# A change to a kernel

A Trainium2 kernel in raw Bass. Each change is traced through the code before it is run; then its result is given, and at the end why.

## The inputs

From the reference program:

~~~python
kernel_name = 'mk_seq_preln_d1_jaxref_r4_8b9ab8'
~~~

The reference program's inputs, by name, type and shape:

~~~text
L0_attn_x: float32 [2, 1024, 512]
L0_attn_Wq: float32 [512, 64]
L0_attn_Wk: float32 [512, 64]
L0_attn_Wv: float32 [512, 128]
L0_attn_Wo: float32 [128, 512]
L0_attn_Wb: float32 [512, 64]
L0_attn_bb: float32 [64]
L0_attn_Wd: float32 [512, 64]
L0_attn_bd: float32 [64]
L0_ffn_w1: float32 [1408, 512]
L0_ffn_w2: float32 [1408, 512]
L0_ffn_w3: float32 [512, 1408]
~~~

## The kernel

This version passes the check below. Parts that the changes do not touch are left out, as marked.

~~~python
import concourse.bass as bass
from concourse import mybir
from contextlib import ExitStack
class Steps:
    def __init__(self):
        self.n = 0
    def next(self):
        self.n += 1
        return self.n
def build_gated_delta_ternary_ffn(nc, x, Wq, Wk, Wv, Wo, Wb, bb, Wd, bd, w1, w2, w3, out):
    f32, f16, u32 = mybir.dt.float32, mybir.dt.float16, mybir.dt.uint32
    ALU, ACT, AX = mybir.AluOpType, mybir.ActivationFunctionType, mybir.AxisListType
    B, T, D = x.shape
    K, V, H = Wq.shape[1], Wv.shape[1], w1.shape[0]
    P = 128
    C = T // P
    DT, HT = D // P, H // P
# ... lines 18 to 23 left out
    WN = HT * D
# ... lines 25 to 28 left out
    HP = 2 * P
    HS, HS_LAST = 64.0, 16.0
    JD = (HT - 1) // 2
    ROUND = 1.5 * 2.0 ** 23
    QS = 3
    assert B == 2 and 2 * K == P and V == P and DT == 4 and XS * D ** 0.5 < 65504 and XS_FAST * (8 * D) ** 0.5 < 65504 and HS * D < 65504 and 4 * HS_LAST * D < 65504
# ... lines 35 to 39 left out
    with ctx:
# ... lines 41 to 46 left out
        x_sb = sb("x_sb", [P, B, C, D])
# ... lines 48 to 50 left out
        w12T, w3T = sb("w12T", [P, 2 * DT, H], f16), sb("w3T", [P, HT, D], f16)
# ... lines 52 to 62 left out
        xsum = x_wide[:, 0:4 * HP].rearrange("p (n d) -> p n d", n=4)
        xn2_flat = x_wide[:, 4 * HP:8 * HP]
# ... lines 65 to 87 left out
        S = sb("S", [P, V])
        oT = sb("oT", [P, B, P])
        hid = w_nat[:, 0:WN].bitcast(f16).rearrange("p (j s n) -> p s j n", s=2, j=HT)
        T_END = XT + 3 * H + 3 * HP
        XS_AT = {1: (T_END + 8 * P, T_END + 8 * P + XT), 2: (0, T_END + 8 * P + XT + 6 * HP),
# ... lines 93 to 104 left out
        w3T_flat = w3T[:, :, :].rearrange("p a n -> p (a n)").bitcast(f32)
        w_proj16 = w_proj[:, :, :, :].rearrange("p a t n -> p (a t n)").bitcast(f16)
        flat_N = [w_proj16[:, n * 6 * HP:(n + 1) * 6 * HP] for n in range(2)]
# ... lines 108 to 115 left out
        u2_kept = nat[1][:, 3 * H:3 * H + 2 * HP].rearrange("p (s n) -> p s n", s=2)
        u3_kept = nat[1][:, 3 * H + 2 * HP:3 * H + 3 * HP]
        scratch_front = [Scratch(w3T_flat[:, 8 * P * n:8 * P * (n + 1)]) for n in range(2)]
        scratch_late = [Scratch(w_nat[:, WN + at:WN + at + 8 * P]) for at in (XS_AT[2][1], T_END)]
        bank = [pb(f"ffn{n}") for n in range(3)]
# ... lines 121 to 145 left out
        ABS = (slice(0, 2), slice(2, 3))
# ... lines 147 to 170 left out
        dx_done, dy_done, dv_done, dz_done = sem("dx_done"), sem("dy_done"), sem("dv_done"), sem("dz_done")
        x_read, z_read = sem("x_read"), sem("z_read")
        down_done, y_ready, y_stored = sem("down_done"), sem("y_ready"), sem("y_stored")
# ... lines 174 to 191 left out
        def half(b):
            return slice(b * K, (b + 1) * K)
# ... lines 194 to 206 left out
        def scratch(c):
            return (scratch_front if c < GATED else scratch_late)[c % 2]
# ... lines 209 to 264 left out
        def tile(c, b):
            return x_sb[:, b, c, :]
# ... lines 267 to 274 left out
        def xT_S(g):
            at = WN + XS_AT[g][0]
            return w_nat[:, at:at + 4 * 2 * HP].bitcast(f16).rearrange("p (n s t m) -> p n s t m", n=4, s=2, t=2)
        def xT_N(g):
            at = WN + XS_AT[g][1]
            return w_nat[:, at:at + 3 * 2 * HP].bitcast(f16).rearrange("p (n s t m) -> p n s t m", n=3, s=2, t=2)
        def A11(b):
            return xn2(b)[:, 0:HP]
        def A12(b):
            return xn2(b)[:, HP:D]
# ... lines 285 to 288 left out
        def sums_in(c):
            return 16 * len([k for k in range(c + 1) if is_fast(k)])
        def scale_of(c):
            return XS_FAST if is_fast(c) else XS
        def fast_n(g, u):
            return FAST.index(g) * HT + u
        def bank_a(u):
            return (bank[2], pd)[u % 2]
        def bank_c(u):
            return bank[u % 2]
        def hs(g):
            return HS_LAST if g == G - 1 else HS
        keep_at = ([xs[:, b, :, :].rearrange("p s d -> p (s d)").bitcast(f32) for b in range(B)]
                   + [w_nat[:, WN + at:WN + at + 512] for at in (XS_AT[2][1] + 640, XS_AT[2][1] + 640 + 512, T_END)])
        dsum = [f[:, 0:JD * HP].rearrange("p (j n) -> p j n", j=JD)
                for f in (x_all[:, :, :, :].rearrange("p a b d -> p (a b d)"),
                          x_all[:, :, :, :].rearrange("p a b d -> p (a b d)")[:, JD * HP:2 * JD * HP],
                          X[:, :, :].rearrange("p l n -> p (l n)"),
                          w_proj[:, :, :, :].rearrange("p a t n -> p (a t n)"))]
        dsplit = store[:, :, :].rearrange("p c n -> p (c n)").bitcast(f16)[:, 0:8 * JD * HP].rearrange(
            "p (n s j m) -> p n s j m", n=4, s=2, j=JD)
        DT1, DT2, DT3, DT4 = (w_nat[:, WN + at:WN + at + JD * P].bitcast(f16).rearrange("p (j n) -> p j n", j=JD)
                              for at in (0, JD * P, 2 * JD * P, XS_AT[2][1]))
        d_left, d_right = slice(0, HP), slice(HP, D)
        d_rows, d_rest = slice(0, JD), slice(JD, 2 * JD)
        def hid_f32(g, u):
            return keep_at[u] if g == G - 1 and u < JD else hid32[:, u % 2, :]
        def d_bank(name, t):
            return {"x": pab[0][:, t * HP:(t + 1) * HP], "y": pab[1][:, t * HP:(t + 1) * HP],
                    "v": pco[0][:, t * HP:(t + 1) * HP], "z": (pco[1], bank[0])[t][:, 0:HP]}[name]
        def d_tokens(b, t):
            return slice(b * HP + t * P, b * HP + (t + 1) * P)
        def down_bank(g, n):
            if g in FAST:
                return (pd, bank[1], bank[0], pd, bank[2])[n]
            return bank[(2 * HT + n) % 3]
        def hid_at(g, part, j, m):
            at = (m % 2 * 2 + m // 2 if g in FAST else m) * P
            return hid[:, part, j, at:at + P]
        def tiles(ap):
            return ap.rearrange("p (t n) -> p t n", t=DT)
        carried = Steps()
        def carry_wait():
            n = carried.next()
            nc.vector.memset(idle[:, n - 1:n], 0.0)
        block = ctx.enter_context(nc.Block())
        @block.sync
        def _(sp_):
            def load_x(c):
                for b in range(B):
                    sp_.dma_start(x_sb[:, b, c, :], x_v[:, b, c, :]
                                  ).then_inc(xb_in[c][b], 16)
            def load_w(n, h):
                if n < 2:
                    at = slice(0, 6) if h == 0 else slice(6, HT)
                    sp_.dma_start(nat[n].rearrange("p (j c) -> p j c", j=HT)[:, at, :], wn_v[n][:, at, :]
                                  ).then_inc(w_in[n][h], 16)
                else:
                    at = slice(2 * h, 2 * h + 2)
                    sp_.dma_start(nat[2].rearrange("p (t r) -> p t r", t=DT)[:, at, :], w3_v[:, at, :]
                                  ).then_inc(w_in[n][h], 16)
            load_x(0)
            for dst, w in ((wqk[:, :, 0:K], Wq), (wqk[:, :, K:2 * K], Wk), (wbd[:, :, 0:K], Wb),
                           (wbd[:, :, K:2 * K], Wd)):
                sp_.dma_start(dst, w.rearrange("(t p) k -> p t k", p=P)).then_inc(weights_in, 16)
            load_x(1)
            load_x(2)
            sp_.dma_start(wv[:, :, :], Wv.rearrange("(t p) k -> p t k", p=P)).then_inc(wv_in, 16)
# ... lines 357 to 363 left out
            sp_.dma_start(wo[:, :], Wo).then_inc(wo_in, 16)
# ... lines 365 to 368 left out
            def turn_x(c):
                if is_fast(c):
                    cols = slice(c % 2 * P, (c % 2 + 1) * P)
                    sp_.wait_ge(xlo1_ready, c + 1)
                    sp_.dma_start_transpose(xT_N(c // 2)[:, :, :, :, cols].rearrange("p n s t m -> p (n s t) m"),
                                            flat_N[c % 2]).then_inc(xT_in, 16)
                    sp_.wait_ge(xlo0_ready, c + 1)
                    sp_.dma_start_transpose(xT_S(c // 2)[:, :, :, :, cols].rearrange("p n s t m -> p (n s t) m"),
                                            flat_S[c % 2]).then_inc(xS_in, 16)
                    return
                for b in range(B):
                    sp_.wait_ge((xlo0_ready, xlo1_ready)[b], c + 1)
                    sp_.dma_start_transpose(xT_tile(c, b), halves(c)[:, b, :, :].rearrange("p s n -> p (s n)")
                                            ).then_inc(xT_in, 16)
            def store_half(b, cols, tiles):
                sp_.dma_start(out_v[:, b, tiles, cols], x_sb[:, b, tiles, cols]).then_inc(y_stored, 16)
            def store_blocks(g):
                sp_.wait_ge(y_ready, g * DT + 1)
                store_half(0, d_left, slice(2 * g, 2 * g + 2))
                sp_.wait_ge(x_read, 3)
                store_half(1, d_left, slice(2 * g, 2 * g + 2))
                sp_.wait_ge(y_ready, g * DT + 2)
                store_half(0, d_right, slice(2 * g, 2 * g + 1))
                sp_.wait_ge(y_ready, g * DT + 3)
                store_half(1, d_right, slice(2 * g, 2 * g + 2))
                sp_.wait_ge(y_ready, g * DT + 4)
                store_half(0, d_right, slice(2 * g + 1, 2 * g + 2))
            def turn_w12(j):
                sp_.wait_ge(quantised12, j + 1)
                sp_.dma_start_transpose(w12T[:, :, j * P:(j + 1) * P],
                                        q12[:, j % QS, :, :].rearrange("p a n -> p (a n)")
                                        ).then_inc(w12_in[j % QS], 16)
            def turn_w3(j):
                sp_.wait_ge(quantised3, j + 1)
                if j == 0:
                    sp_.wait_ge(stored, GATED)
                sp_.dma_start_transpose(w3T[:, j, :].rearrange("p (t n) -> p t n", t=DT), q3[:, j % QS, :]
                                        ).then_inc(w3_in[j % QS], 16)
            def store_y(g, m):
                sp_.wait_ge(y_ready, 4 * g + m + 1)
                sp_.dma_start(out_v[:, m % 2, 2 * g + m // 2, :],
                              x_sb[:, m % 2, 2 * g + m // 2, :]).then_inc(y_stored, 16)
            turn_x(0)
            turn_w12(0)
            turn_x(1)
            for j in range(1, W12_FRONT):
                turn_w12(j)
            for g in range(G):
                for u in range(UNITS):
                    if g == 0:
                        for j in W12_AT.get(u, ()):
# ... lines 420 to 427 left out
            sp_.wait_ge(y_stored, 16 * (4 * G + 1))
        @block.gpsimd
        def _(pool):
# ... lines 431 to 451 left out
            def rstd(c, n, mv, rs, scale, after=None):
                var = mv[:, c, :, 1]
                link(nc.gpsimd.tensor_tensor(ve[:, n, :], var, rconst[:, 0, :], ALU.add))
                link(nc.gpsimd.tensor_tensor(rs0[:, n, :], ve[:, n, :], rconst[:, 1, :], ALU.pow))
                link(nc.gpsimd.tensor_tensor(rs1[:, n, 0, :], rs0[:, n, :], rs0[:, n, :], ALU.mult))
                link(nc.gpsimd.tensor_tensor(rs1[:, n, 1, :], rs1[:, n, 0, :], ve[:, n, :], ALU.mult))
                link(nc.gpsimd.tensor_scalar(rs1[:, n, 0, :], rs1[:, n, 1, :], -0.5 * scale, 1.5 * scale,
                                             ALU.mult, ALU.add))
                return nc.gpsimd.tensor_tensor(rs[:, c, :], rs1[:, n, 0, :], rs0[:, n, :], ALU.mult)
            def norm(c):
                pool.wait_ge(stats_ready, steady(c) + 1)
                link(rstd(c, c, mv, rs, 1.0))
                nc.gpsimd.tensor_scalar(shift[:, c:c + 1], mv[:, c, 0, 0:1], rs[:, c, 0:1], -1.0,
                                        ALU.mult, ALU.mult).then_inc(rstd_ready, 1)
            def gates(c):
                s = scratch(c)
                pool.wait_ge(z_copied, c + 1)
                pool.wait_ge(bias_in, 64)
                nc.gpsimd.tensor_scalar(s.z_pos, kept(c, 2, 3), bias[:, 1:2], 0.0, ALU.add, ALU.max)
                pool.wait_ge(z_ready, c + 1)
                pool.wait_ge(u_ready, c + 1)
                link(nc.gpsimd.tensor_tensor(s.sp[:, 0, :], s.u_1, s.e_d, ALU.subtract))
                link(nc.gpsimd.tensor_tensor(s.sp[:, 1, :], s.z_pos, s.z_ln, ALU.add))
                link(nc.gpsimd.tensor_tensor(s.sp[:, 1, :], s.sp[:, 1, :], s.sp[:, 0, :], ALU.subtract))
                link(nc.gpsimd.tensor_tensor(kept(c, 2, 3), s.sp[:, 1, :], kept(c, 1, 2), ALU.mult))
                pool.wait_ge(beta_ready, c + 1)
                nc.gpsimd.tensor_tensor(kept(c, 1, 2), kept(c, 0, 1), kept(c, 3, 4),
                                        ALU.mult).then_inc(stored, 1)
            def fetch(c):
# ... lines 481 to 483 left out
                for l in range(NL):
                    t = (kept(c, 3, 4) if l == 0 else tot_of(c, l)).rearrange("p (n two) -> p n two", two=2)
                    m = factors(c, l).rearrange("p (a n two) -> p a n two", a=2, two=2)
                    prod = nc.gpsimd.tensor_tensor(tot_of(c, l + 1), t[:, :, 0], t[:, :, 1], ALU.mult)
# ... lines 488 to 494 left out
                nc.gpsimd.tensor_tensor(own[:, c % 2, :], kept(c, 0, 1), Gk(c, 0), ALU.mult).then_inc(own_ready, 1)
            def round12(j):
                for n in range(2):
                    at = nat[n][:, j * D:(j + 1) * D]
                    done = nc.gpsimd.tensor_scalar(at, at, inv[:, n:n + 1], ROUND, ALU.mult, ALU.add)
                done.then_inc(pool_rounded12, 1)
            def round3(k):
                t, h = k % DT, k // DT
                at = nat[2][:, t * H + R3_CUT[h]:t * H + R3_CUT[h + 1]]
                nc.gpsimd.tensor_scalar(at, at, inv[:, 2:3], ROUND, ALU.mult, ALU.add).then_inc(pool_rounded3, 1)
# ... lines 505 to 533 left out
            def sums0(c):
# ... lines 535 to 539 left out
                link(nc.gpsimd.tensor_tensor(xsum[:, 0, :], A11(1), A12(1), ALU.add))
# ... lines 541 to 543 left out
            def hidden_b(g, u):
                n = fast_n(g, u)
                pool.wait_ge(hi_ready, g * HT + u - 1)
                pool.wait_ge(lo_ready, g * HT + u - 1)
                pool.wait_ge(sig_b_ready, n + 1)
                pool.wait_ge(up_b_ready, n + 1)
                if g == G - 1 and u > JD + 1:
                    pool.wait_ge(d24_ready, u - JD - 1)
                nc.gpsimd.tensor_tensor(hid_f32(g, u)[:, HP:2 * HP], sig[:, u % 2, HP:2 * HP], up[:, u % 2, HP:2 * HP],
                                        ALU.mult).then_inc(pool_hid, 1)
            def hidden_a(g, u):
                n = fast_n(g, u)
                pool.wait_ge(sig_a_ready, n + 1)
                pool.wait_ge(up_a_ready, n + 1)
                nc.gpsimd.tensor_tensor(hid_f32(g, u)[:, 0:HP], sig[:, u % 2, 0:HP], up[:, u % 2, 0:HP],
                                        ALU.mult).then_inc(pool_hid, 1)
                if g == G - 1 and u < JD:
                    pool.wait_ge(pool_hid, 2 * n + 2)
                    nc.gpsimd.tensor_tensor(dsum[2][:, u, :], hid_f32(g, u)[:, 0:HP], hid_f32(g, u)[:, HP:2 * HP],
                                            ALU.subtract).then_inc(d3_ready, 1)
            make_masks(range(3, NL))
            make_masks(range(0, 3))
            norm(2)
            gates(0)
            fetch(0)
            gates(1)
            norm(4)
            fetch(1)
            norm(5)
            norm(6)
            norm2(0)
            norm(7)
            xlo(0)
            xlo(1)
            gates(2)
            fetch(2)
            gates(3)
            for u in range(UNITS):
                for s, c in POOL_AT.get((0, u), ()):
                    if s != "fetch" or c == 3:
                        attn(s, c)
                if u == 3:
                    pool.wait_ge(steps_done, 2)
                    for j in R12_POOL:
                        round12(j)
                    for k in R3_POOL:
                        round3(k)
            gates(4)
            fetch(4)
            gates(5)
            fetch(5)
            for g in FAST:
                for k in range(HT + 2):
                    if k > 1:
                        hidden_a(g, k - 2)
                    if (g, k) == (FAST[0], 2):
                        gates(6)
# ... lines 601 to 607 left out
                if g == 1:
                    gates(7)
        @block.scalar
        def _(act):
# ... lines 612 to 655 left out
            def exps(c):
                s = scratch(c)
# ... lines 658 to 664 left out
            def absum(i):
                n, q = i // QU, i % QU
                act.wait_ge(w_in[n][q // 2], 16)
                k = ABS_ACT.index(i)
                if k > 1:
                    act.wait_ge(abs_done, k - 1)
                nc.scalar.activation(abs_out[k % 2], tiles(nat[n][:, q * SL:(q + 1) * SL]), ACT.Abs,
                                     accum_out=abs_part[:, n, q:q + 1]).then_inc(abs_done, 1)
# ... lines 673 to 692 left out
            def attn(s, c):
# ... lines 694 to 702 left out
                if s == "xhiN":
                    act.wait_ge(xT_in, tokens_in(c - 2))
                    act.wait_ge(xn2_ready, B * c + 2)
                    nc.scalar.activation(split_N[c % 2][:, :, 0, :],
                                         xn2_flat[:, HP:4 * HP].rearrange("p (n d) -> p n d", n=3), ACT.Copy
# ... lines 708 to 749 left out
            absum(3)
            attn("gt", 0)
            apply(4)
            absum(4)
# ... lines 754 to 757 left out
            absum(2)
            attn("gt", 1)
            absum(5)
            vcopy(3)
            absum(6)
# ... lines 763 to 766 left out
            absum(7)
            vcopy(4)
            absum(8)
# ... lines 770 to 783 left out
            absum(9)
            sign12(2)
            def group(g):
                for u in range(UNITS):
# ... lines 788 to 793 left out
                    if 1 <= u <= HT:
# ... lines 795 to 797 left out
                        nc.scalar.activation(hid[:, 0, u - 1, :], hid32[:, (u - 1) % 2, :],
# ... lines 799 to 812 left out
            def seed(g, u):
# ... lines 814 to 817 left out
                else:
                    act.wait_ge(y_ready, g * DT - 1 + u)
                nc.scalar.activation(bank_c(u)[:, 0:HP], bank_a(u)[:, 0:HP], ACT.Copy).then_inc(seeded, 1)
            def keep_u2(g, u):
# ... lines 822 to 825 left out
                nc.scalar.activation(u2_kept[:, u % 2, :], bank_a(u)[:, 0:HP], ACT.Copy, scale=hs(g) / XS_FAST
                                     ).then_inc(u2_ready, 1)
            def keep_u3(g, u):
# ... lines 829 to 832 left out
                nc.scalar.activation(u3_kept[:, :], bank_a(u)[:, 0:HP], ACT.Copy, scale=hs(g) / XS_FAST
                                     ).then_inc(u3_ready, 1)
            def sigmoid_a(g, u):
# ... lines 836 to 839 left out
                nc.scalar.activation(sig[:, u % 2, 0:HP], bank_c(u)[:, 0:HP], ACT.Sigmoid,
                                     scale=1.0 / XS_FAST).then_inc(sig_a_ready, 1)
            def sigmoid_b(g, u):
# ... lines 843 to 846 left out
                nc.scalar.activation(sig[:, u % 2, HP:2 * HP], bank_a(u)[:, 0:HP], ACT.Sigmoid,
                                     scale=1.0 / XS_FAST).then_inc(sig_b_ready, 1)
            def hidden_hi(g, u):
# ... lines 850 to 852 left out
                nc.scalar.activation(hid[:, 0, u, :], hid_f32(g, u), ACT.Copy).then_inc(hi_ready, 1)
            def down_hi_early():
                act.wait_ge(d24_ready, JD)
                nc.scalar.activation(dsplit[:, 1, 0, :, :], dsum[1], ACT.Copy).then_inc(dhi_ready, 1)
                nc.scalar.activation(dsplit[:, 0, 0, :, :], dsum[0], ACT.Copy).then_inc(dhi_ready, 1)
            def down_hi_late():
                act.wait_ge(d3_ready, JD)
                nc.scalar.activation(dsplit[:, 2, 0, :, :], dsum[2], ACT.Copy).then_inc(dhi_ready, 1)
                nc.scalar.activation(dsplit[:, 3, 0, :, :], dsum[3], ACT.Copy).then_inc(dhi_ready, 1)
# ... lines 862 to 899 left out
        def _(dve):
# ... lines 901 to 913 left out
            def quick_norm2(c):
                dve.wait_ge(guess2_ready, 1)
                link(nc.vector.scalar_tensor_tensor(rs1[:, C + c, 0, :], mv2[:, c, :, 1], LN_EPS, rs0[:, C + c, :],
                                                    ALU.add, ALU.mult))
                link(nc.vector.scalar_tensor_tensor(rs1[:, C + c, 1, :], rs1[:, C + c, 0, :], -0.5 * XS,
                                                    rs0[:, C + c, :], ALU.mult, ALU.mult))
                nc.vector.scalar_tensor_tensor(rs2[:, c, :], rs1[:, C + c, 1, :], 1.5 * XS, rs0[:, C + c, :],
                                               ALU.add, ALU.mult).then_inc(rstd2_ready, 1)
# ... lines 922 to 928 left out
            def quick_apply(c):
                for b in range(B):
                    guess, scaled, root = rs0[:, c, b:b + 1], rs1[:, c, 0, b:b + 1], rs1[:, c, 1, b:b + 1]
                    dve.wait_ge(guess_ready, B * QUICK.index(c) + b + 1)
                    link(nc.vector.scalar_tensor_tensor(scaled, mv[:, c, b, 1:2], LN_EPS, guess, ALU.add, ALU.mult))
                    link(nc.vector.scalar_tensor_tensor(root, scaled, -0.5, guess, ALU.mult, ALU.mult))
                    link(nc.vector.scalar_tensor_tensor(rs[:, c, b:b + 1], root, 1.5, guess, ALU.add, ALU.mult))
                    if c > 1:
                        dve.wait_ge(tile_T, 2 * c - 3 + b)
                    nc.vector.tensor_scalar(xn[:, c % 2, b, :], tile(c, b), mv[:, c, b, 0:1], rs[:, c, b:b + 1],
                                            ALU.subtract, ALU.mult).then_inc((xn0_ready, xn1_ready)[b], 1)
            def evacuate_T(c):
                dve.wait_ge(v_done, c - 1)
                dve.wait_ge(tile_T, 2 * c + 1)
                nc.vector.tensor_copy(turned(c)[:, :, 0, :], tiles(t_bank(c, 0)[:, :])).then_inc(xnT0_ready, 1)
                dve.wait_ge(tile_T, 2 * c + 2)
                nc.vector.tensor_copy(turned(c)[:, :, 1, :], tiles(t_bank(c, 1)[:, :])).then_inc(xnT1_ready, 1)
            def mean_var(c):
                for b in range(B):
                    dve.wait_ge(xb_in[c][b], 16)
                statistics(c, stats, mv, stats_ready)
            def apply(c):
                dve.wait_ge(rstd_ready, steady(c) + 1)
                if c > 1:
                    dve.wait_ge(tile_T, 2 * c - 2)
                nc.vector.tensor_scalar(xn[:, c % 2, 1, :], tile(c, 1), mv[:, c, 1, 0:1], rs[:, c, 1:2],
                                        ALU.subtract, ALU.mult).then_inc(xn1_ready, 1)
            def gates(c):
                s = scratch(c)
                dve.wait_ge(z_ready, c + 1)
                nc.vector.tensor_scalar(s.u_1, s.e_d, 1.0, -1.0, ALU.add, ALU.add).then_inc(u_ready, 1)
                link(nc.vector.tensor_scalar(s.e_b, s.e_b, 1.0, None, ALU.add))
                nc.vector.reciprocal(kept(c, 3, 4), s.e_b).then_inc(beta_ready, 1)
            def absum(i):
                n, q = i // QU, i % QU
                dve.wait_ge(w_in[n][q // 2], 16)
                return nc.vector.tensor_reduce(abs_part[:, n, q:q + 1], nat[n][:, q * SL:(q + 1) * SL], AX.X,
                                               ALU.add, apply_absolute_value=True)
            def sum_up(which):
                dve.wait_ge(abs_done, ABS_ACT_DONE[which])
                nc.vector.tensor_reduce(abs_sum[:, ABS[which]], abs_part[:, ABS[which], :], AX.X,
                                        ALU.add).then_inc(abs_summed, 1)
            def steps(which):
                dve.wait_ge(sums_spread, which + 1)
                link(nc.vector.tensor_scalar(gamma[:, ABS[which]], sums_at(which), 1.0 / (H * D), Q_EPS,
                                             ALU.mult, ALU.add))
                nc.vector.reciprocal(inv[:, ABS[which]], gamma[:, ABS[which]]).then_inc(steps_done, 1)
                dve.wait_ge(steps_done, which + 1)
            def round12(j):
                for n in range(2):
                    at = nat[n][:, j * D:(j + 1) * D]
                    done = nc.vector.tensor_scalar(at, at, inv[:, n:n + 1], ROUND, ALU.mult, ALU.add)
                done.then_inc(rounded12, 1)
            def chain(c, levels):
                for l in levels:
                    n, h = P // 2 ** (l + 1), 2 ** l
                    step = nc.vector.tensor_tensor(
                        FG(c, l + 1).rearrange("p (n h) -> p n h", h=h),
                        FG(c, l).rearrange("p (n h) -> p n h", h=h),
                        factors(c, l).unsqueeze(2).broadcast_to([P, 4 * n, h]), ALU.mult)
# ... lines 989 to 992 left out
            def attn(s, c):
# ... lines 994 to 1024 left out
                if s == "sums":
# ... lines 1026 to 1029 left out
                    link(nc.vector.tensor_tensor(xsum[:, 0, :], A11(1), A12(1), ALU.add))
# ... lines 1031 to 1056 left out
                if s == "state" and c < C - 1:
                    dve.wait_ge(o_done, c + 1)
                    for b in range(B):
                        if c == 0:
                            done = nc.vector.tensor_copy(S[half(b), :], upd_at[half(b), :])
                        else:
                            done = nc.vector.scalar_tensor_tensor(
                                S[half(b), :], S[half(b), :], tot_of(c, NL)[half(b), :], upd_at[half(b), :],
                                ALU.mult, ALU.add)
                    done.then_inc(state_ready, 1)
                if s in ("resid", "resid0", "resid1"):
                    dve.wait_ge(attn_done, c + 1)
                    for b in {"resid": (0, 1), "resid0": (0,), "resid1": (1,)}[s]:
                        done = nc.vector.tensor_tensor(tile(c, b), tile(c, b), wo_bank(c, b)[:, :], ALU.add)
# ... lines 1071 to 1075 left out
                if s == "apply":
# ... lines 1077 to 1082 left out
                    for b in range(B):
                        nc.vector.tensor_scalar(xn2(b), tile(c, b), mv2[:, c, b, 0:1], rs2[:, c, b:b + 1],
                                                ALU.subtract, ALU.mult).then_inc(xn2_ready, 1)
                if s == "xlo" and is_fast(c):
                    dve.wait_ge(xT_in, tokens_in(c - 2))
                    dve.wait_ge(xhi_ready, B * c + 1)
                    nc.vector.tensor_tensor(split_N[c % 2][:, :, 1, :],
                                            xn2_flat[:, HP:4 * HP].rearrange("p (n d) -> p n d", n=3),
                                            split_N[c % 2][:, :, 0, :], ALU.subtract).then_inc(xlo1_ready, 1)
                elif s == "xlo":
                    if c > 1:
                        dve.wait_ge(xT_in, tokens_in(c - 2))
                    dve.wait_ge(xhi_ready, B * c + 2)
                    nc.vector.tensor_tensor(halves(c)[:, 1, 1, :], xn2(1), halves(c)[:, 1, 0, :],
                                            ALU.subtract).then_inc(xlo1_ready, 1)
            nc.vector.memset(unround[:, :], -ROUND)
            nc.vector.memset(sc[:, :, :], 0.0)
            nc.vector.memset(tmk[:, :, :], 1.0)
            nc.vector.memset(ones[:, :], 1.0).then_inc(filled, 1)
            quick_stats(0)
            quick_apply(0)
            quick_stats(1)
            quick_apply(1)
            mean_var(2)
            quick_stats(3)
            apply(2)
            gates(0)
            quick_apply(3)
            mean_var(4)
            gates(1)
            attn("chain0", 0)
            attn("chain1", 0)
            absum(0)
            attn("masks", 0)
            apply(4)
            attn("chain0", 1)
            attn("chain1", 1)
            attn("state", 0)
            mean_var(5)
            attn("masks", 1)
            attn("resid", 0)
            apply(5)
            attn("state", 1)
            mean_var(6)
            attn("norm2", 0)
            link(absum(1))
            apply(6)
            attn("resid", 1)
            sum_up(0)
            attn("apply", 0)
            mean_var(7)
            steps(0)
            attn("norm2", 1)
            round12(0)
            quick_norm2(1)
            apply(7)
            attn("xlo", 0)
            attn("apply", 1)
# ... lines 1141 to 1143 left out
            gates(2)
            round12(2)
            absum(10)
            link(absum(11))
# ... lines 1148 to 1152 left out
            gates(3)
            def weight_sum(n):
# ... lines 1155 to 1158 left out
                if n == 2:
                    done = nc.vector.tensor_tensor(T2, T3, gate_w[0], ALU.add)
# ... lines 1161 to 1167 left out
            def add_out(g, m):
                y = tile(2 * g + m // 2, m % 2)
                dve.wait_ge(down_done, g * DT + m + 1)
                nc.vector.scalar_tensor_tensor(y, down_bank(g, m)[:, :], 1.0 / HS, y, ALU.mult, ALU.add
                                               ).then_inc(y_ready, 1)
            def group(g):
                for u in range(UNITS):
                    for s, c in DVE_AT.get((g, u - 0.5), ()):
                        attn(s, c)
                    if u < HT:
# ... lines 1178 to 1182 left out
                        nc.vector.scalar_tensor_tensor(hid32[:, u % 2, :], bank[(2 * u + 1) % 3][:, :],
                                                       HS / XS, sig[:, u % 2, :], ALU.mult,
                                                       ALU.mult).then_inc(hid_ready, 1)
                    if 1 <= u <= HT:
                        dve.wait_ge(hi_ready, g * HT + u)
                        nc.vector.tensor_tensor(hid[:, 1, u - 1, :], hid32[:, (u - 1) % 2, :],
                                                hid[:, 0, u - 1, :], ALU.subtract).then_inc(lo_ready, 1)
                    if u == HT + 2:
                        add_out(g, u - HT)
                    if u >= HT:
                        for s, c in DVE_AT.get((g, u), ()):
                            attn(s, c)
                        if u == HT:
                            gates(4)
                        if u != HT + 2:
                            add_out(g, u - HT)
                    if u > HT:
                        for c in GATES_AT.get(u, ()):
                            gates(c)
# ... lines 1202 to 1212 left out
            def up_b(g, u):
# ... lines 1214 to 1218 left out
                nc.vector.scalar_tensor_tensor(up[:, u % 2, HP:2 * HP], bank_c(u)[:, 0:HP], hs(g) / XS_FAST,
                                               u3_kept[:, :], ALU.mult, ALU.add).then_inc(up_b_ready, 1)
            def up_a(g, u):
# ... lines 1222 to 1226 left out
                nc.vector.scalar_tensor_tensor(up[:, u % 2, 0:HP], bank_c(u)[:, 0:HP], hs(g) / XS_FAST,
                                               u2_kept[:, u % 2, :], ALU.mult, ALU.add).then_inc(up_a_ready, 1)
            def hidden_lo(g, u):
                dve.wait_ge(hi_ready, g * HT + u + 1)
                nc.vector.tensor_tensor(hid[:, 1, u, :], hid_f32(g, u), hid[:, 0, u, :],
                                        ALU.subtract).then_inc(lo_ready, 1)
            def down_weights(n):
                left, right = w3T[:, :, d_left], w3T[:, :, d_right]
                if n == 0:
                    done = nc.vector.tensor_tensor(DT3, right[:, d_rest, :], right[:, d_rows, :], ALU.subtract)
                if n == 1:
                    done = nc.vector.tensor_tensor(DT2, DT3, left[:, d_rows, :], ALU.add)
                if n == 2:
                    done = nc.vector.tensor_tensor(DT4, left[:, d_rest, :], DT2, ALU.subtract)
                if n == 3:
                    done = nc.vector.tensor_tensor(DT1, right[:, d_rows, :], left[:, d_rows, :], ALU.subtract)
                done.then_inc(dT_ready, 1)
                dve.wait_ge(dT_ready, n + 1)
            def down_sums(g, p):
                dve.wait_ge(pool_hid, 2 * fast_n(g, JD + p) + 2)
                link(nc.vector.tensor_tensor(dsum[0][:, p, :], hid_f32(g, p)[:, HP:2 * HP],
                                             hid_f32(g, JD + p)[:, HP:2 * HP], ALU.add))
                link(nc.vector.tensor_tensor(dsum[1][:, p, :], dsum[0][:, p, :], hid_f32(g, p)[:, 0:HP], ALU.subtract))
                nc.vector.tensor_tensor(dsum[3][:, p, :], hid_f32(g, JD + p)[:, 0:HP], dsum[1][:, p, :],
                                        ALU.subtract).then_inc(d24_ready, 1)
            def down_lo(n, nth):
                dve.wait_ge(dhi_ready, nth)
                nc.vector.tensor_tensor(dsplit[:, n, 1, :, :], dsum[n], dsplit[:, n, 0, :, :],
                                        ALU.subtract).then_inc(dlo_ready, 1)
            def add_block(g, b, cols, name, t=None):
                if t is None:
                    y = x_sb[:, b, 2 * g:2 * g + 2, cols]
                    part = {"x": pab[0], "y": pab[1], "v": pco[0]}[name][:, :].rearrange("p (t n) -> p t n", t=2)
                else:
                    y = x_sb[:, b, 2 * g + t, cols]
                    part = d_bank(name, t)
                return nc.vector.scalar_tensor_tensor(y, part, 1.0 / HS_LAST, y, ALU.mult, ALU.add)
            def down_group(g):
                dve.wait_ge(dx_done, 1)
                add_block(g, 0, d_left, "x").then_inc(x_read, 1)
                down_lo(1, 1)
                hidden_lo(g, HT - 1)
                down_lo(0, 2)
                dve.wait_ge(dx_done, 2)
                add_block(g, 0, d_right, "x").then_inc(x_read, 1)
                down_lo(2, 3)
                dve.wait_ge(dy_done, 1)
                dve.wait_ge(x_read, 1)
                add_block(g, 0, d_left, "y").then_inc(y_ready, 1)
                down_lo(3, 4)
                dve.wait_ge(dz_done, 1)
                for t in range(2):
                    read = add_block(g, 1, d_right, "z", t)
                read.then_inc(z_read, 1)
                dve.wait_ge(dv_done, 1)
                link(add_block(g, 1, d_left, "v"))
                dve.wait_ge(dx_done, 3)
                add_block(g, 1, d_left, "x").then_inc(x_read, 1)
                dve.wait_ge(dz_done, 2)
                dve.wait_ge(x_read, 2)
                add_block(g, 0, d_right, "z", 0).then_inc(y_ready, 1)
                dve.wait_ge(dx_done, 4)
                dve.wait_ge(z_read, 1)
                add_block(g, 1, d_right, "x").then_inc(y_ready, 1)
                dve.wait_ge(dz_done, 3)
                add_block(g, 0, d_right, "z", 1).then_inc(y_ready, 1)
            def fast_group(g):
                for k in range(HT + 1):
                    for s, c in DVE_AT.get((g, k), ()):
                        attn(s, c)
                    if k > 0:
                        up_b(g, k - 1)
                    for s, c in DVE_AT.get((g, k + 0.5), ()):
                        attn(s, c)
                    if k > 1:
                        hidden_lo(g, k - 2)
                    if g == G - 1 and k == HT:
                        down_sums(g, JD - 1)
                    if k > 0:
                        up_a(g, k - 1)
                    if (g, k) == (FAST[0], 1):
                        gates(6)
                    if g == G - 1 and JD <= k - 2 and k < HT:
                        down_sums(g, k - 2 - JD)
                if g == G - 1:
                    down_group(g)
                    return
                for s, c in DVE_AT.get((g, HT + 1), ()):
                    attn(s, c)
                hidden_lo(g, HT - 1)
                for u in range(HT, UNITS):
# ... lines 1318 to 1323 left out
                    if (g, u) == (1, HT + 2):
                        gates(7)
# ... lines 1326 to 1334 left out
        def _(pe):
# ... lines 1336 to 1471 left out
            def bank_free(g, n):
                m = n - 3
                if m < 0:
                    if n < 2 and g > 0:
                        pe.wait_ge(y_ready, g * DT - 1 + n)
# ... lines 1477 to 1479 left out
                else:
                    pe.wait_ge(y_ready, g * DT + m - 2 * HT + 1)
            def group(g):
                pe.wait_ge(xT_in, tokens_in(2 * g + 1))
                for u in range(UNITS):
                    if u < HT:
                        if g == 0:
                            pe.wait_ge(w12_in[u % QS], 16 * (u // QS + 1))
                        for a in range(2):
# ... lines 1489 to 1492 left out
                            for t in range(DT):
                                for part in range(2):
                                    done = nc.tensor.matmul(
                                        bank[n % 3][:, :], w12T[:, a * DT + t, u * P:(u + 1) * P],
                                        xT(g)[:, part, t, :],
                                        start=t == 0 and part == 0, stop=t == DT - 1 and part == 1)
# ... lines 1499 to 1509 left out
                                product1(g + 1, 0)
                            down(g, m, n, PARTS_IN_TURN)
                    for s, c in PE_AT.get((g, u), ()):
                        attn(s, c)
                    if g == 0 and u == 0:
                        spread(1)
            PARTS_IN_TURN = [(part, j) for part in range(2) for j in range(HT)]
            LATE_LAST = ([(part, j) for part in range(2) for j in range(HT - 3)]
                         + [(part, j) for j in range(HT - 3, HT) for part in range(2)])
            def down(g, m, n, order):
                part, j = order[n]
                done = nc.tensor.matmul(down_bank(g, m)[:, :], hid_at(g, part, j, m), w3T[:, j, :], start=n == 0,
                                        stop=n == 2 * HT - 1)
                if n == 2 * HT - 1:
                    done.then_inc(down_done, 1)
            def plain(b, rest):
                return hid[:, :, JD * rest:JD * (rest + 1), b * HP:(b + 1) * HP]
            def half_block(name, acts, weights, n, fresh):
                t, r = n // (2 * JD), n % (2 * JD)
                part, j = r // JD, r % JD
                first = n == 0 if name != "z" else r == 0
                return nc.tensor.matmul(d_bank(name, t), acts[:, part, j, t * P:(t + 1) * P], weights[:, j, :],
                                        start=fresh and first, stop=r == 2 * JD - 1, skip_group_check=True)
            def rest_block(name, b, cols, t):
                for part in range(2):
                    done = nc.tensor.matmul(d_bank(name, t), hid[:, part, HT - 1, d_tokens(b, t)], w3T[:, HT - 1, cols],
                                            start=False, stop=part == 1, skip_group_check=True)
                return done
            def down_blocks(g):
                N = 4 * JD
                left, right = w3T[:, :, d_left], w3T[:, :, d_right]
                product5(g, HT - 1)
                for n in range(4):
                    half_block("x", plain(0, 0), left[:, d_rows, :], n, True)
                product4(g, HT - 1)
                for n in range(4, 12):
                    half_block("x", plain(0, 0), left[:, d_rows, :], n, True)
                product3(g, HT - 1)
                for n in range(12, N):
                    done = half_block("x", plain(0, 0), left[:, d_rows, :], n, True)
                done.then_inc(dx_done, 1)
                pe.wait_ge(hi_ready, g * HT + 2 * JD)
                pe.wait_ge(lo_ready, g * HT + 2 * JD)
                for n in range(N):
                    half_block("y", plain(0, 1), left[:, d_rest, :], n, True)
                pe.wait_ge(dT_ready, 4)
                for n in range(N):
                    half_block("v", plain(1, 1), DT4, n, True)
                pe.wait_ge(x_read, 1)
                pe.wait_ge(dlo_ready, 1)
                for n in range(N):
                    done = half_block("x", dsplit[:, 1, :, :, :], DT2, n, False)
# ... lines 1562 to 1564 left out
                for t in range(2):
                    done = rest_block("y", 0, d_left, t)
                done.then_inc(dy_done, 1)
                for t in range(2):
                    done = rest_block("v", 1, d_left, t)
                done.then_inc(dv_done, 1)
                pe.wait_ge(up_a_ready, fast_n(g, HT - 1) + 1)
                pe.wait_ge(dlo_ready, 2)
                for n in range(N):
                    done = half_block("z", dsplit[:, 0, :, :, :], DT1, n, True)
                done.then_inc(dz_done, 1)
                pe.wait_ge(x_read, 2)
                pe.wait_ge(dlo_ready, 3)
                for n in range(N):
                    done = half_block("x", dsplit[:, 2, :, :, :], DT3, n, False)
                done.then_inc(dx_done, 1)
                pe.wait_ge(z_read, 1)
                pe.wait_ge(dlo_ready, 4)
                for n in range(N // 2):
                    half_block("z", dsplit[:, 3, :, :, :], right[:, d_rest, :], n, False)
                rest_block("z", 0, d_right, 0).then_inc(dz_done, 1)
                pe.wait_ge(x_read, 3)
                for t in range(2):
                    done = rest_block("x", 1, d_right, t)
                done.then_inc(dx_done, 1)
                for n in range(N // 2, N):
                    half_block("z", dsplit[:, 3, :, :, :], right[:, d_rest, :], n, False)
                rest_block("z", 0, d_right, 1).then_inc(dz_done, 1)
            def product(out, weights, u, tokens, first):
                for t in range(2):
                    for part in range(2):
                        done = nc.tensor.matmul(out[:, 0:HP], weights[:, t, u * P:(u + 1) * P], tokens[:, part, t, :],
                                                start=first and t == 0 and part == 0, stop=t == 1 and part == 1, skip_group_check=not first)
                return done
            def product1(g, u):
                n = fast_n(g, u)
                if u > 1:
                    pe.wait_ge(sig_b_ready, n - 1)
                else:
                    if u == 0:
                        pe.wait_ge(y_ready, g * DT - 2)
                    elif g > FAST[0]:
                        pe.wait_ge(y_ready, g * DT)
                    pe.wait_ge(steps_done, 2)
                    if n > 1:
                        pe.wait_ge(sig_b_ready, n - u)
                product(bank_a(u), gate_w[0], u, xT_N(g)[:, 1, :, :, :], True).then_inc(m1_done, 1)
            def product6(g, u):
                pe.wait_ge(seeded, fast_n(g, u) + 1)
                if u == 0:
                    pe.wait_ge(xS_in, sums_in(2 * g + 1))
# ... lines 1616 to 1632 left out
            def fast_group(g):
# ... lines 1634 to 1664 left out
                for n in range(6, 2 * HT):
                    part, j = LATE_LAST[n]
                    pe.wait_ge((hi_ready, lo_ready)[part], g * HT + j + 1)
# ... lines 1668 to 1670 left out
                for m in range(1, DT):
                    if m < 3:
                        pe.wait_ge(up_a_ready, fast_n(g, HT - 3 + m) + 1)
                    else:
                        pe.wait_ge(y_ready, g * DT + 1)
# ... lines 1676 to 1707 left out
~~~

## The check

Each version is built for the chip and then run in the instruction-level simulator with its race detector on. The run must end, and the outputs must be finite and agree with the reference within bounds. A version can fail by a data race, a semaphore race, a deadlock, NaN or inf, wrong values, a read of memory that it has not written, or a refusal by the build. The simulator fills memory that was never written with NaN and refuses most reads of bytes that still belong to an earlier tile. The race detector takes semaphore waits and drains, with what follows from them, as order. Queue order serves between TensorE's matmuls and transposes, except in the row-tile case below; on another engine it does not order a compute instruction's write after an earlier compute instruction's read, whatever the distance. It also counts as data races, when nothing orders them, two engines on one PSUM bank and 32-partition quadrant, reads included; two matmuls from different row tiles of one tiling mode into one bank and quadrant; and two Pool instructions in which different Q7 cores both read or both write the same 16 partitions, the cores being counted from each operand's start partition. A wait on an engine's compute instruction covers its earlier compute instructions. Most reads of SBUF or PSUM bytes last written under another tensor's name are refused, padding included.

## Change 1, to the kernel above

~~~diff
--- before.py
+++ after.py
@@ -310,6 +310,7 @@
         DT1, DT2, DT3, DT4 = (w_nat[:, WN + at:WN + at + JD * P].bitcast(f16).rearrange("p (j n) -> p j n", j=JD)
                               for at in (0, JD * P, 2 * JD * P, XS_AT[2][1]))
         d_left, d_right = slice(0, HP), slice(HP, D)
+        d_last = [slice(HP + h * P, HP + (h + 1) * P) for h in range(2)]
         d_rows, d_rest = slice(0, JD), slice(JD, 2 * JD)
         def hid_f32(g, u):
             return keep_at[u] if g == G - 1 and u < JD else hid32[:, u % 2, :]
@@ -391,8 +392,9 @@
                 store_half(0, d_right, slice(2 * g, 2 * g + 1))
                 sp_.wait_ge(y_ready, g * DT + 3)
                 store_half(1, d_right, slice(2 * g, 2 * g + 2))
-                sp_.wait_ge(y_ready, g * DT + 4)
-                store_half(0, d_right, slice(2 * g + 1, 2 * g + 2))
+                for h in range(2):
+                    sp_.wait_ge(y_ready, g * DT + 4 + h)
+                    store_half(0, d_last[h], slice(2 * g + 1, 2 * g + 2))
             def turn_w12(j):
                 sp_.wait_ge(quantised12, j + 1)
                 sp_.dma_start_transpose(w12T[:, :, j * P:(j + 1) * P],
@@ -1288,8 +1290,11 @@
                 dve.wait_ge(dx_done, 4)
                 dve.wait_ge(z_read, 1)
                 add_block(g, 1, d_right, "x").then_inc(y_ready, 1)
-                dve.wait_ge(dz_done, 3)
-                add_block(g, 0, d_right, "z", 1).then_inc(y_ready, 1)
+                for h in range(2):
+                    dve.wait_ge(dz_done, 3 + h)
+                    y = x_sb[:, 0, 2 * g + 1, d_last[h]]
+                    nc.vector.scalar_tensor_tensor(y, d_bank("z", 1)[:, h * P:(h + 1) * P], 1.0 / HS_LAST, y,
+                                                   ALU.mult, ALU.add).then_inc(y_ready, 1)
             def fast_group(g):
                 for k in range(HT + 1):
                     for s, c in DVE_AT.get((g, k), ()):
@@ -1530,6 +1535,18 @@
                 first = n == 0 if name != "z" else r == 0
                 return nc.tensor.matmul(d_bank(name, t), acts[:, part, j, t * P:(t + 1) * P], weights[:, j, :],
                                         start=fresh and first, stop=r == 2 * JD - 1, skip_group_check=True)
+            def last_block(acts, n, h):
+                r = n % (2 * JD)
+                part, j = r // JD, r % JD
+                return nc.tensor.matmul(d_bank("z", 1)[:, h * P:(h + 1) * P], acts[:, part, j, P:2 * P],
+                                        w3T[:, JD + j, d_last[h]], start=False, stop=r == 2 * JD - 1,
+                                        skip_group_check=True)
+            def last_rest(h):
+                for part in range(2):
+                    done = nc.tensor.matmul(d_bank("z", 1)[:, h * P:(h + 1) * P], hid[:, part, HT - 1, d_tokens(0, 1)],
+                                            w3T[:, HT - 1, d_last[h]], start=False, stop=part == 1,
+                                            skip_group_check=True)
+                return done
             def rest_block(name, b, cols, t):
                 for part in range(2):
                     done = nc.tensor.matmul(d_bank(name, t), hid[:, part, HT - 1, d_tokens(b, t)], w3T[:, HT - 1, cols],
@@ -1587,9 +1604,10 @@
                 for t in range(2):
                     done = rest_block("x", 1, d_right, t)
                 done.then_inc(dx_done, 1)
-                for n in range(N // 2, N):
-                    half_block("z", dsplit[:, 3, :, :, :], right[:, d_rest, :], n, False)
-                rest_block("z", 0, d_right, 1).then_inc(dz_done, 1)
+                for h in range(2):
+                    for n in range(N // 2, N):
+                        last_block(dsplit[:, 3, :, :, :], n, h)
+                    last_rest(h).then_inc(dz_done, 1)
             def product(out, weights, u, tokens, first):
                 for t in range(2):
                     for part in range(2):
~~~

### Trace

1. The hunks in order.
 - New name `d_last`: two column slices, 256:384 and 384:512, since HP = 256 and P = 128.
 - `store_blocks`: the last store, 256 columns after `y_ready >= g*DT + 4`, becomes two 128-column stores after +4 and +5. It touches `y_ready`, `y_stored` and `x_sb` batch 0, tile 2g+1.
 - `down_group`: the last `add_block(g, 0, d_right, "z", 1)` after `dz_done >= 3` becomes two half-width adds after `dz_done >= 3` and `>= 4`.
 - New helpers `last_block` and `last_rest`: matmuls of 128 columns into halves of `d_bank("z", 1)`.
 - `down_blocks`: the final z loop is run for h = 0 and then h = 1, each ending in an increment of `dz_done`.

2. Slices and shapes. `d_right` is `slice(HP, D)` = 256:512, and `d_last[0]`, `d_last[1]` cover it without overlap. The DVE operand `y = x_sb[:, 0, 2 * g + 1, d_last[h]]` is [128, 128], and `d_bank("z", 1)[:, h * P:(h + 1) * P]` is [128, 128] fp32 in PSUM. There is one PSUM tensor input and one SBUF input, both legal on the Vector engine. The matmul has lhsT [128, 128], rhs [128, 128] and output [128, 128] inside one bank. Shapes agree.

3. Does the split compute the same products? Previously, for n in N/2..N-1 with N = 4*JD, `half_block` took r = n % (2*JD), part = r // JD, j = r % JD, and weights `right[:, d_rest, :][:, j]`, which is `w3T[:, JD + j, 256:512]`. `last_block` takes `w3T[:, JD + j, d_last[h]]` with the same acts: t = 1 gives `t * P:(t + 1) * P` = 128:256, and the new code writes `P:2 * P`. `d_tokens(0, 1)` is 128:256, as before. The sums match column by column.

4. Accumulation flags. The first z pass uses `fresh=True`; for name "z" `first` is `r == 0`, so n = N/2 starts the t = 1 group over all 256 columns. Every new matmul has `start=False`. Could h = 0 clear bits that h = 1 needs? No, since nothing there carries `start=True`, and the bits of columns 0:256 stay set from the first pass. Values accumulate correctly.

5. Counts of `dz_done`. Increments: 1 after the DT1 pass, 2 after `rest_block("z", 0, d_right, 0)`, 3 after `last_rest(0)`, 4 after `last_rest(1)`. DVE waits: 1, 2, then 3 and 4. Each wait meets its own increment, and PE needs nothing from DVE after `x_read >= 3`, so no cycle arises.

6. Counts of `y_ready` in the last group, above g*DT: the y-left add gives 1, z tile 0 gives 2, x right gives 3, half h = 0 gives 4, half h = 1 gives 5. The stores wait for 4 with `d_last[0]` and 5 with `d_last[1]`. Each store reads columns already added. This closes.

7. Where is `d_bank("z", 1)`? The definition is `"z": (pco[1], bank[0])[t][:, 0:HP]`, so t = 1 is `bank[0][:, 0:256]`. The first half is columns 0:128 (bytes 0:512 per partition) and the second is columns 128:256 (bytes 512:1024). A bank is 2 KiB per partition, so both halves lie in one bank, on all four quadrants.

8. What overlaps at h = 0? PE issues `last_block(..., n, 0)` for 2*JD matmuls and then the two of `last_rest(0)`, whose last one does `.then_inc(dz_done, 1)` to 3. DVE then passes `dve.wait_ge(dz_done, 3 + h)` with h = 0 and reads `bank[0][:, 0:128]`. PE proceeds straight to h = 1: `last_block(..., n, 1)` writes `bank[0][:, 128:256]` for 2*JD + 2 matmuls. Is there a wait between `last_rest(0)` and the first h = 1 matmul? The loop body has none; the last PE wait before is `pe.wait_ge(x_read, 3)`, which DVE raised before the z tile 0 add, and so before this read.

9. Could the columns being disjoint save it? The Trainium skill's page on PSUM says that two engines on one bank × quadrant at once collide even with disjoint columns, that the hardware does not arbitrate, and that guarding is by bank × quadrant and not by address. The check counts this as a data race. DVE read h = 0 comes after `dz_done` 3; the h = 1 writes come after the same increment in PE order; no edge joins them either way. `dve.wait_ge(dz_done, 4)` orders only the second read. In the old code all writes to `bank[0]` preceded `dz_done` 3, so the single read was alone. The suspicion stands, on every schedule.

10. Was the old order safe from the z tile 0 add? That add, like all its operands, uses `pco[1]`, a different tensor from `bank[0]`; the t = 1 writes beside it are those of the unchanged code and touch another bank.

11. The end of the sync queue. `sp_.wait_ge(y_stored, 16 * (4 * G + 1))` matches 4(G-1) tile stores plus 5 in `store_blocks`. The change makes 6 stores, so 16*(4G+2) increments arrive and the final wait can be met with one transfer's worth of increments still missing. Different stores' engine increments can fill the count, which is a second fault, at the very end of the kernel. It sits behind the PSUM overlap in time, since the last store follows both adds.

12. Weighing. Slices, products, flags and the two handshake counts hold. The PSUM overlap on `bank[0]` between the first half's DVE read and the second half's matmuls is unordered and certain, and it is reached before the unchanged final wait on `y_stored`. The forecast is a data race reported as a bank conflict, with the short final count as a lesser alternative.

Verdict before the run: it fails with a data race (chance of passing: 3 in 100).

### Result

The version failed with a data race.

~~~text
PsumBankConflict: PSUM bank conflict (core 0): DVE READ(ffn0) and the earlier PE WRITE(ffn0) both use PSUM bank 0, partitions 0-31, and nothing orders them: the earlier instruction is PE instruction #2118 and engine DVE is only synchronized with PE instructions through #2106.
Prior Instruction I-5939 :  PE Matmult out=[dt.float32@ffn0_set+128:[[512, 128], [1, 128]]] in=[dt.float16@w3T_set+5504:[[5632, 128], [1, 128]], dt.float16@w_nat_set+10880:[[37888, 128], [1, 128]]] start_tensor_calc=False stop_tensor_calc=True tile_size=(128, 128) tile_position=(0, 0)  update:S[dz_done]++1
Current Instruction I-3330 : DVE TensorScalarPtr wait:S[dz_done]>=3 out=[dt.float32@x_sb_set+3840:[[8192, 128], [1, 128]]] in=[dt.float32@ffn0_set:[[512, 128], [1, 128]], 0.0625, dt.float32@x_sb_set+3840:[[8192, 128], [1, 128]]] op0=AluOpType.mult reverse0=False op1=AluOpType.add reverse1=False apply_transpose=False is_tensor_scalar_addr=False is_scalar_tensor_tensor=True is_tensor_tensor_scan=False negate_second_output=False  update:S[y_ready]++1
~~~

## Trying a fix

Steps 7 to 9 found it: PE #2118 is `last_rest(1)` writing `ffn0` from column 128, while the DVE read waiting `dz_done` >= 3 is ordered only through #2106, `last_rest(0)`. The halves need separate banks from the DT1 pass onward. Step 11's short `y_stored` count needs mending too.

~~~diff
--- before.py
+++ after.py
@@ -318,4 +318,6 @@
             return {"x": pab[0][:, t * HP:(t + 1) * HP], "y": pab[1][:, t * HP:(t + 1) * HP],
                     "v": pco[0][:, t * HP:(t + 1) * HP], "z": (pco[1], bank[0])[t][:, 0:HP]}[name]
+        def last_bank(h):
+            return bank[h][:, 0:P]
         def d_tokens(b, t):
             return slice(b * HP + t * P, b * HP + (t + 1) * P)
@@ -428,5 +430,5 @@
                         store_y(g, u - HT)
             store_blocks(G - 1)
-            sp_.wait_ge(y_stored, 16 * (4 * G + 1))
+            sp_.wait_ge(y_stored, 16 * (4 * G + 2))
         @block.gpsimd
         def _(pool):
@@ -1264,4 +1266,7 @@
                     part = d_bank(name, t)
                 return nc.vector.scalar_tensor_tensor(y, part, 1.0 / HS_LAST, y, ALU.mult, ALU.add)
+            def add_last(g, b, h):
+                y = x_sb[:, b, 2 * g + 1, d_last[h]]
+                return nc.vector.scalar_tensor_tensor(y, last_bank(h), 1.0 / HS_LAST, y, ALU.mult, ALU.add)
             def down_group(g):
                 dve.wait_ge(dx_done, 1)
@@ -1278,6 +1283,7 @@
                 down_lo(3, 4)
                 dve.wait_ge(dz_done, 1)
-                for t in range(2):
-                    read = add_block(g, 1, d_right, "z", t)
+                add_block(g, 1, d_right, "z", 0)
+                for h in range(2):
+                    read = add_last(g, 1, h)
                 read.then_inc(z_read, 1)
                 dve.wait_ge(dv_done, 1)
@@ -1293,7 +1299,5 @@
                 for h in range(2):
                     dve.wait_ge(dz_done, 3 + h)
-                    y = x_sb[:, 0, 2 * g + 1, d_last[h]]
-                    nc.vector.scalar_tensor_tensor(y, d_bank("z", 1)[:, h * P:(h + 1) * P], 1.0 / HS_LAST, y,
-                                                   ALU.mult, ALU.add).then_inc(y_ready, 1)
+                    add_last(g, 0, h).then_inc(y_ready, 1)
             def fast_group(g):
                 for k in range(HT + 1):
@@ -1536,13 +1540,13 @@
                 return nc.tensor.matmul(d_bank(name, t), acts[:, part, j, t * P:(t + 1) * P], weights[:, j, :],
                                         start=fresh and first, stop=r == 2 * JD - 1, skip_group_check=True)
-            def last_block(acts, n, h):
+            def last_block(acts, weights, n, h, fresh):
                 r = n % (2 * JD)
                 part, j = r // JD, r % JD
-                return nc.tensor.matmul(d_bank("z", 1)[:, h * P:(h + 1) * P], acts[:, part, j, P:2 * P],
-                                        w3T[:, JD + j, d_last[h]], start=False, stop=r == 2 * JD - 1,
-                                        skip_group_check=True)
+                return nc.tensor.matmul(last_bank(h), acts[:, part, j, P:2 * P],
+                                        weights[:, j, h * P:(h + 1) * P], start=fresh and r == 0,
+                                        stop=r == 2 * JD - 1, skip_group_check=True)
             def last_rest(h):
                 for part in range(2):
-                    done = nc.tensor.matmul(d_bank("z", 1)[:, h * P:(h + 1) * P], hid[:, part, HT - 1, d_tokens(0, 1)],
+                    done = nc.tensor.matmul(last_bank(h), hid[:, part, HT - 1, d_tokens(0, 1)],
                                             w3T[:, HT - 1, d_last[h]], start=False, stop=part == 1,
                                             skip_group_check=True)
@@ -1588,6 +1592,9 @@
                 pe.wait_ge(up_a_ready, fast_n(g, HT - 1) + 1)
                 pe.wait_ge(dlo_ready, 2)
-                for n in range(N):
-                    done = half_block("z", dsplit[:, 0, :, :, :], DT1, n, True)
+                for n in range(N // 2):
+                    half_block("z", dsplit[:, 0, :, :, :], DT1, n, True)
+                for h in range(2):
+                    for n in range(N // 2, N):
+                        done = last_block(dsplit[:, 0, :, :, :], DT1, n, h, True)
                 done.then_inc(dz_done, 1)
                 pe.wait_ge(x_read, 2)
@@ -1607,5 +1614,5 @@
                 for h in range(2):
                     for n in range(N // 2, N):
-                        last_block(dsplit[:, 3, :, :, :], n, h)
+                        last_block(dsplit[:, 3, :, :, :], right[:, d_rest, :], n, h, False)
                     last_rest(h).then_inc(dz_done, 1)
             def product(out, weights, u, tokens, first):
~~~

The first half now lives in `bank[0]` and the second in `bank[1]`, so the first read shares no bank with later matmuls. The batch 1 add reads both before `z_read`. The new risk is an older reader of `bank[1]`: its unit HT-2 use ends with `up_a`, which the wait for unit HT-1 covers, and the unchanged path to `down_bank` relies on the same. Six final stores match 4 * G + 2. Left-out lines keep a small doubt. Chance of passing: 90 in 100.

The patched version passed the check.

The pass confirms that separate banks for the halves clear the conflict; the patched version was not run on a chip. It cures the fault and keeps the early read, its overlap and the split stores, at the cost of a second bank and split DT1 matmuls and batch 1 adds. "The halves need separate banks" is too strong: order within one bank would also do. That `bank[1]` is free rests partly on left-out lines. The `y_stored` count was not tested alone.

## Why change 1 failed

The deciding rule, printed in the check and in the Trainium skill's PSUM page, is that two engines may not use one bank and quadrant unordered, even at disjoint columns. Before the change, the third `dz_done` increment followed the last matmul into `bank[0]`, and batch 0's add from that bank waited for it. After the change the third increment comes before the second half's matmuls into the same bank, and the first half's add waits only for that increment.

A chip would be harmed where the two overlap: that page measured `PSUM_COLLISION`, status 1004, and wrong data for the reader.

The trace in hindsight. Steps 7 to 9 decided it, and they hold. Step 10 is false in "like all its operands, uses `pco[1]`": that add also reads and writes `x_sb`; only its PSUM input is in `pco[1]`. Its conclusion, another bank, stands. Step 11's count holds: 4(G-1) + 6 = 4G + 2 stores against a wait for 16 * (4 * G + 1). It rests on left-out lines for which store calls each group makes. Its fault was not run to a verdict: the patched version keeps six stores in `store_blocks` and waits for 16 * (4 * G + 2). The result settles the doubt about disjoint columns, not the one about `y_stored`.

To carry over. When an accumulation is split by columns so that a reader can start on the first part, check whether the parts share a PSUM bank and quadrant, and whether anything orders the later parts' matmuls against the early read. When stores are split too, recount the final completion wait.
